# Graph network: gated, filter/core, attention and convolution layers over 200000 edges

A Trainium2 kernel in raw Bass, and a series of changes to it. Each change is traced through the code, then its result is given.

The kernel runs one instruction stream per engine, ordered by hand with the semaphores listed in `NAMES`. The 200000 edges form 1563 tiles of 128, and 1664 steps each pair one tile with one window of 128 destination nodes; `t_row` holds the tile of each step and `w_row` its window. The sync engine loads the 16-wide edge attributes in 13 blocks of 128 tiles, six slots of `x_flat` at a time, and `gate_block` on the vector engine multiplies a slot in place by the weights and sums it into `gate_t`. Tensor engine products of the tile data with the one-hot `sel` then spread sources, destinations and gates over the steps, in four chunks of 416. The layers that follow loop over groups of eight steps: the Pool queue gathers or scatters rows, the tensor engine forms one-hot sums in PSUM, and the scalar and vector engines evacuate them, with a semaphore count at each hand-over.

## The inputs

The reference program's inputs, by name, type and shape:

~~~text
x: float32 [12500, 64]
src: int32 [200000]
dst: int32 [200000]
edge_attr_16: float32 [200000, 16]
edge_attr_64: float32 [200000, 64]
L0_gnn_W_edge: float32 [16, 1]
L0_gnn_b_edge: float32 [1]
L0_gnn_W_node: float32 [64, 64]
L0_gnn_b_node: float32 [64]
L1_gnn_W_filter: float32 [64, 192]
L1_gnn_b_filter: float32 [64]
L1_gnn_gamma_filter: float32 [64]
L1_gnn_beta_filter: float32 [64]
L1_gnn_W_core: float32 [64, 192]
L1_gnn_b_core: float32 [64]
L1_gnn_gamma_core: float32 [64]
L1_gnn_beta_core: float32 [64]
L2_gnn_W: float32 [64, 64]
L2_gnn_a: float32 [128]
L3_gnn_W1: float32 [64, 64]
L3_gnn_b1: float32 [64]
L3_gnn_W2: float32 [64, 64]
L3_gnn_b2: float32 [64]
~~~

## The kernel

This version passes the check below. Parts that the changes do not touch are left out, as marked.

~~~python
from collections import namedtuple
from contextlib import ExitStack
import concourse.bass as bass
from concourse import mybir
ALU = mybir.AluOpType
ACT = mybir.ActivationFunctionType
AX = mybir.AxisListType
F32 = mybir.dt.float32
BF16 = mybir.dt.bfloat16
I32 = mybir.dt.int32
P = 128
N = 12500
E = 200000
D = 64
K16 = 16
W = -(-N // P)
NP = W * P
FULL_W = N // P
TAIL_N = N - FULL_W * P
T = -(-E // P)
FULL_T = E // P
HALF = E - FULL_T * P
TB = -(-T // P)
TAIL_T = FULL_T - (TB - 1) * P
G = 8
PAIR = 2 * G
S = -(-(T + W - 1) // P) * P
SB = S // P
ITER = S // PAIR
SPAD = S + 2 * PAIR
CH = S // 4
NOWHERE = 1 << 20
TRASH = NP
SROWS = NP + P
LANES = 4
WPC = 7
CHUNKS = W // WPC
D1 = D + 1
D2 = D + 2
ZEROS = 195
BIG = 2.0 ** 100
EPS = 1e-5
assert SB == TB and CHUNKS * WPC == W and CHUNKS % 2 == 0 and ITER % 2 == 0 and ITER * PAIR == S and CH <= 512 and SROWS * D1 // P % ZEROS == 0
def build(nc, x, src, dst, ea16, ea64, w_edge, b_edge, w_node, b_node,
          w_filter, b_filter, gamma_f, beta_f, w_core, b_core, gamma_c, beta_c,
          w_att, a_att, w1, b1, w2, b2, out):
    with ExitStack() as ctx:
        def sb(name, shape, dt=F32):
            return ctx.enter_context(nc.sbuf_tensor(name, shape, dt))
        def sem(name):
            return ctx.enter_context(nc.semaphore(name))
        def dram(name, shape, dt=F32):
            return nc.dram_tensor(name, shape, dt, kind="Internal").ap()
# ... lines 54 to 126 left out
        xt_at, xs_at = W * D1 - 2 * WPC * P, W * D1 - 2 * WPC * P - 2 * WPC * D
        xs = [aux_flat[:, xs_at + k * WPC * D:xs_at + (k + 1) * WPC * D].rearrange("p (w f) -> p w f", f=D) for k in range(2)]
        xt = [aux_flat[0:D, xt_at + k * WPC * P:xt_at + (k + 1) * WPC * P] for k in range(2)]
        ps = ctx.enter_context(nc.psum_tensor("ps", [P, 8, 512], F32))
        def region(k, n):
            return ps[:, k // 4, (k % 4) * P:(k % 4) * P + n]
        ps_flat = ps[:, :, :].rearrange("p a b -> p (a b)")
        def regions(bank, n):
            return ps[:, bank:bank + 2, :].rearrange("p c (k f) -> p (c k) f", f=P)[:, :, 0:n]
        def by_bank(ap):
            return ap.rearrange("p (k c) f -> p c k f", c=2)
        src_t = buf_a[:, :, :, :].rearrange("p a b c -> p (a b) c")[:, 0:TB, :].bitcast(I32)
        dst_t = buf_b[:, :, :, :].rearrange("p a b c -> p (a b) c")[:, 0:TB, :].bitcast(I32)
        src_f = buf_c[:, :, :, :].rearrange("p a b c -> p (a b) c")[:, 0:TB, :]
        dst_f = buf_d[:, :, :, :].rearrange("p a b c -> p (a b) c")[:, 0:TB, :]
        gate_t = aux[:, :, :].rearrange("p a b -> p (a b)")[:, 0:TB * P].rearrange("p (b e) -> p b e", e=P)
        t_row = aux[:, :, :].rearrange("p a b -> p (a b)")[:, TB * P:TB * P + S]
        w_row = aux[:, :, :].rearrange("p a b -> p (a b)")[:, TB * P + S:TB * P + 2 * S]
        scr_i = rows[:, :, :, :].rearrange("p a b c -> p (a b c)").bitcast(I32)
        step_i = acc_flat[:, 0:S].bitcast(I32)
        step_f = acc_flat[:, S:2 * S]
        junk = acc_flat[:, 2 * S:3 * S]
        EB = P * K16
        sel = tab_flat[:, 0:TB * CH].rearrange("p (b s) -> p b s", s=CH)
        x_flat = tab_flat
        tab_d = tab_flat[:, 0:W * D].rearrange("p (w f) -> p w f", f=D)
        scratch = tab_flat[:, W * D:2 * W * D].rearrange("p (w f) -> p w f", f=D)
        stage = buf_a[:, :, :, :].rearrange("p a b c -> p (a b) c")
        NAMES = """pool_turn consts_made iotas_made tiles_clean tiles_loaded weights_loaded bias_loaded x_clean x_loaded
            ea_loaded0 ea_loaded1 ea_clean dve key_ready keyrow_made tcol_ready trow_made trow_copied sel_made sel_used steps_made gate_lin gate_done
            wt_made wt_copied wa_made fill_ready fill0 fill1 fill2 fill3
            node_in node_xs node_xt node_xtc node_out node_evac stage_full stage_free tab_stored
            l0_src l0_srow l0_og l0_s l0_idxf l0_b l0_bc l0_out l0_outc l0_sfree l0_done l0_dve lanes_done lane_in0 lane_in1 lane_in2 lane_in3 lane_again
            l1_idx l1_gfree l1_o l1_t l1_tc l1_ys l1_y l1_sq l1_yv l1_s1 l1_s2 l1_yfree l1_ybank e_turn e0 e1 e2 e3 ys0 ys1 l1_got0 l1_got1
            stat_done bn_ready bn_made bn_copied
            lb_y0 lb_y1 lb_y2 lb_y3 lb_z lb_zfree lb_o lb_min bn_rows lb_exp lb_dve lb_msg lb_made lb_out lb_accfree lb_acc
            ln_var ln_std
            l2_idx l2_got0 l2_got1 l2_nm l2_mask l2_max l2_maskfree l2_mx l2_hst0 l2_hst1 l2_hfree
            mx_done l2b_h0 l2b_h1 l2b_h2 l2b_h3 l2b_hfree l2b_o l2b_t l2b_tc l2b_s l2b_arg l2b_exp l2b_dve l2b_ow l2b_o32 l2b_out l2b_accfree l2b_acc
            elu_in elu_out gcn_in0 gcn_in1 gcn_st0 gcn_st1
            g0_idx g0_got0 g0_got1 g0_o g0_out g0_accfree g0_gfree g0_acc
            g1_idx g1_got0 g1_got1 g1_o g1_out g1_accfree g1_gfree g1_acc
            result_ready result_stored""".split()
        s = namedtuple("Semaphores", NAMES)(*[sem(n) for n in NAMES])
        fill = [s.fill0, s.fill1, s.fill2, s.fill3]
        y_in = [s.lb_y0, s.lb_y1, s.lb_y2, s.lb_y3]
# ... lines 173 to 175 left out
        def bc(ap, shape):
            return ap.to_broadcast(shape)
        def step_slice(t, g):
            return t[:, bass.ds(g * G, G)]
        def step_col(t, g, u):
            return t[:, bass.ds(g * G + u, 1)]
        def load8(engine, table, g, top):
            _, v = nc.values_load_multi_w_load_instructions(
                table[:, bass.ds(g * G, G)], engines=(engine,), min_val=0, max_val=top,
                skip_runtime_bounds_check_because="the table's entries are clamped to it")
            return v
        def load1(engine, table, g, top):
            _, v = nc.values_load_multi_w_load_instructions(
                table[:, bass.ds(g * G, 1)], engines=(engine,), min_val=0, max_val=top,
                skip_runtime_bounds_check_because="the table's entries are clamped to it")
            return v[0]
        def one_hot(engine, to, g):
            return engine.tensor_tensor(to, bc(iota[:, :].unsqueeze(1), [P, G, P]),
                                        bc(step_slice(dst_s, g).unsqueeze(2), [P, G, P]), ALU.is_equal)
        def window(t, w, n, start=0):
            return t[:, bass.ds(w, 1), start:start + n].rearrange("p a b -> p (a b)")
        block = ctx.enter_context(nc.Block())
        WN, WC, WF, WA = 0, D, 4 * D, 7 * D
        TN, TS, TE, TA, T1 = 0, D, 5 * D, 7 * D, 7 * D + D2
        a2 = sb("a2", [D, 2])
        w12 = sb("w12", [D, 2, D])
        @block.sync
        def _(sp):
            sp.wait_ge(s.tiles_clean, 2)
            body = (TB - 1) * P * P
            for tile, arr in ((src_t, src), (dst_t, dst)):
                sp.dma_start(tile[:, 0:TB - 1, :], arr[0:body].rearrange("(b t e) -> t b e", t=P, e=P)).then_inc(s.tiles_loaded, 16)
                sp.dma_start(tile[0:TAIL_T, TB - 1, :],
                             arr[body:FULL_T * P].rearrange("(t e) -> t e", e=P)).then_inc(s.tiles_loaded, 16)
                sp.dma_start(tile[TAIL_T:TAIL_T + 1, TB - 1, P - HALF:P],
                             arr[FULL_T * P:E].rearrange("(a e) -> a e", a=1)).then_inc(s.tiles_loaded, 16)
            sp.dma_start(we_bc[:, :], w_edge.rearrange("k a -> (a k)").partition_broadcast(P)).then_inc(s.weights_loaded, 16)
            sp.dma_start(be_c[:, :], b_edge.partition_broadcast(P)).then_inc(s.weights_loaded, 16)
            def load_ea(b, slot, done):
                view = x_flat[:, slot * EB:(slot + 1) * EB]
                if b < TB - 1:
                    sp.dma_start(view, ea16[b * P * P:(b + 1) * P * P, :].rearrange("(t e) k -> t (e k)", e=P)).then_inc(done, 16)
                else:
                    sp.dma_start(view[0:TAIL_T, :], ea16[b * P * P:FULL_T * P, :].rearrange("(t e) k -> t (e k)", e=P)).then_inc(done, 16)
                    sp.dma_start(view[TAIL_T:TAIL_T + 1, (P - HALF) * K16:EB],
                                 ea16[FULL_T * P:E, :].rearrange("(a e) k -> a (e k)", a=1)).then_inc(done, 16)
            for b in range(6):
                load_ea(b, b, s.ea_loaded0)
            sp.dma_start(wsm[0:D, WN:WN + D], w_node).then_inc(s.weights_loaded, 16)
            sp.dma_start(wsm[0:D, WC:WC + 3 * D], w_core).then_inc(s.weights_loaded, 16)
            sp.dma_start(wsm[0:D, WF:WF + 3 * D], w_filter).then_inc(s.weights_loaded, 16)
            sp.dma_start(wsm[0:D, WA:WA + D], w_att).then_inc(s.weights_loaded, 16)
            with nc.allow_non_contiguous_dma(reason="128 single elements, once"):
                sp.dma_start(a2[:, :], a_att.rearrange("(k d) -> d k", k=2)).then_inc(s.weights_loaded, 16)
            sp.dma_start(w12[:, 0, :], w1).then_inc(s.weights_loaded, 16)
            sp.dma_start(w12[:, 1, :], w2).then_inc(s.weights_loaded, 16)
            sp.dma_start(bias0[:, :], b_node.partition_broadcast(P)).then_inc(s.bias_loaded, 16)
            sp.dma_start(bias_d[:, 0:D], b_core.partition_broadcast(P)).then_inc(s.bias_loaded, 16)
            sp.dma_start(bias_d[:, D:2 * D], b_filter.partition_broadcast(P)).then_inc(s.bias_loaded, 16)
            sp.dma_start(bias3[:, 0, :], b1.partition_broadcast(P)).then_inc(s.bias_loaded, 16)
            sp.dma_start(bias3[:, 1, :], b2.partition_broadcast(P)).then_inc(s.bias_loaded, 16)
            for k, (gam, half) in enumerate(((gamma_c, 0), (gamma_f, 1), (beta_c, 0), (beta_f, 1))):
                sp.dma_start(bn_col[half * D:half * D + D, 2 + k // 2:3 + k // 2], gam.rearrange("(d a) -> d a", a=1)).then_inc(s.bias_loaded, 16)
            sp.wait_ge(s.x_clean, 1)
            sp.dma_start(x_n[:, 0:FULL_W, :], x[0:FULL_W * P, :].rearrange("(w p) f -> p w f", p=P)).then_inc(s.x_loaded, 16)
            sp.dma_start(x_n[0:TAIL_N, FULL_W, :], x[FULL_W * P:N, :]).then_inc(s.x_loaded, 16)
            for part, n in ((1, 6), (2, 1)):
                sp.wait_ge(s.ea_clean, part)
                for b in range(n):
                    load_ea(6 * part + b, b, s.ea_loaded1)
            sp.wait_ge(s.lanes_done, 1)
            def lane_rows(k):
                return lane_tab[k][0:NP, :].rearrange("(p w) f -> p w f", p=P)
            tab_l = tab_flat[:, 0:W * D1].rearrange("p (w f) -> p w f", f=D1)
            for k, to in ((0, acc[:, :, :]), (1, aux[:, :, :]), (2, tab_l)):
                sp.dma_start(to, lane_rows(k)).then_inc(lane_in[k], 16)
            sp.wait_ge(s.lane_again, 1)
            sp.dma_start(aux[:, :, :], lane_rows(3)).then_inc(lane_in[3], 16)
            def store_tab(table, n, base):
                with sp.Fori(0, CHUNKS // 2) as i:
                    for k in range(2):
                        c = i * 2 + k
                        sp.wait_ge(s.stage_full, c + (base + 1))
                        sp.dma_start(table.rearrange("(p w) f -> p w f", p=P)[:, bass.ds(c * WPC, WPC), :],
                                     stage[:, WPC * k:WPC * (k + 1), 0:n]).then_inc(s.tab_stored, 16)
                        sp.wait_ge(s.tab_stored, c * 16 + (base + 1) * 16)
                        sp.sem_inc(s.stage_free, 1)
            store_tab(src_tab, 2 * D, 0)
            y_out = [s.ys0, s.ys1]
            def load_edges(g, q):
                starts = load8(mybir.EngineType.SP, row_s, g, E - P)
                for u in range(G):
                    sp.dma_start(ea_s[:, q, u, :], ea64[bass.ds(starts[u], P), :]).then_inc(e_in[q], 16)
            def l1_pair(i, half, first):
                for b in range(2):
                    g = i * 2 + b
                    sp.wait_ge(s.l1_t, g + 1)
                    sp.sem_inc(s.e_turn, 1)
                    load_edges(g + 4, 2 * half + b)
                if not first:
                    for b in range(2):
                        sp.wait_ge(y_out[b], i * 16)
# ... lines 278 to 295 left out
            with sp.Fori(0, ITER // 2) as i:
                for q in range(4):
                    g = i * 4 + q
                    sp.wait_ge(s.lb_zfree, g + 1)
                    sp.dma_start(y_buf[:, q, :, :].rearrange("p u f -> p (u f)"),
                                 y_stash[bass.ds(g, 1), :, :].rearrange("a p f -> (a p) f")).then_inc(y_in[q], 16)
            store_tab(att_tab, D2, CHUNKS)
            got, h_out = [s.l2_got0, s.l2_got1], [s.l2_hst0, s.l2_hst1]
# ... lines 304 to 312 left out
            with sp.Fori(0, ITER // 2) as i:
                for q in range(4):
                    g = i * 4 + q
                    sp.wait_ge(s.l2b_hfree, g + 1)
                    sp.dma_start(l2b_h[q // 2][:, q % 2, :, :].rearrange("p u f -> p (u f)"),
                                 h_stash[bass.ds(g, 1), :, :].rearrange("a p f -> (a p) f")).then_inc(h_in[q], 16)
            for k, (ready, stored) in enumerate(((s.gcn_in0, s.gcn_st0), (s.gcn_in1, s.gcn_st1))):
                sp.wait_ge(ready, 1)
# ... lines 321 to 326 left out
        def _(pool):
            pool.memset(zeros[:, :], 0.0).then_inc(s.fill_ready, 1)
            pool.memset(src_t, 0).then_inc(s.tiles_clean, 1)
            pool.memset(dst_t, NOWHERE).then_inc(s.tiles_clean, 1)
            pool.iota(step_i, [[1, S]], base=0, channel_multiplier=0).then_inc(s.iotas_made, 1)
            pool.iota(scr_i[:, 0:TB], [[P, TB]], base=0, channel_multiplier=1).then_inc(s.iotas_made, 1)
            pool.memset(x_n[:, FULL_W, :], 0.0).then_inc(s.x_clean, 1)
            pool.wait_ge(s.fill_ready, 1)
            runs = SROWS * D1 // P // ZEROS
# ... lines 336 to 338 left out
            with pool.Fori(0, ITER) as i:
                for b in range(2):
# ... lines 341 to 343 left out
                    for u in range(G):
# ... lines 345 to 347 left out
                        pool.indirect_dma_start(lane_tab[k][:, :], bass.IndirectOffsetOnAxis(ap=idx[:, b, u:u + 1], axis=0),
                                                rows[:, b, u, 0:D1], None, compute_op=ALU.add).then_inc(fill[k], 16)
            for k in range(LANES):
                pool.wait_ge(fill[k], 16 + 64 * ITER)
            pool.sem_inc(s.lanes_done, 1)
            def gathers(table, n, to, idx_ready, turn, free, got):
                with pool.Fori(0, ITER) as i:
                    for b in range(2):
                        pool.wait_ge(idx_ready, i * 2 + b + 1)
                        pool.sem_inc(turn, 1)
                        pool.wait_ge(free, i * 2 + b + 1)
                        pool.sem_inc(turn, 1)
                        for u in range(G):
                            pool.indirect_dma_start(to[:, b, u, 0:n], None, table[:, :],
                                                    bass.IndirectOffsetOnAxis(ap=idx[:, b, u:u + 1], axis=0)).then_inc(got[b], 16)
            pool.wait_ge(s.tab_stored, CHUNKS * 16)
            gathers(src_tab, 2 * D, buf_b, s.l1_idx, s.pool_turn, s.l1_gfree, [s.l1_got0, s.l1_got1])
# ... lines 365 to 384 left out
        def _(act):
            act.wait_ge(s.weights_loaded, 16 * 9)
            act.wait_ge(s.gate_lin, 1)
            act.activation(gate_t, gate_t, ACT.Sigmoid, bias=be_c[:, 0:1]).then_inc(s.gate_done, 1)
# ... lines 389 to 394 left out
            def node_copies(base, view):
                def x_copy(c, k):
                    act.activation(xs[k], view[:, bass.ds(c * WPC, WPC), :], ACT.Copy).then_inc(s.node_xs, 1)
                def xt_copy(c, k):
                    act.wait_ge(s.node_xt, c + (base + 1))
                    act.wait_ge(s.node_out, c + (base + 1))
                    act.activation(xt[k], ps[0:D, 2 * k:2 * k + 2, :].rearrange("p a b -> p (a b)")[:, 0:WPC * P],
                                   ACT.Copy).then_inc(s.node_xtc, 1)
# ... lines 403 to 412 left out
            def l0_gates_copy(g, b):
                act.wait_ge(s.l0_b, g + 1)
                act.activation(buf_d[:, b, :, :], regions(2 * b, P), ACT.Copy).then_inc(s.l0_bc, 1)
            def l0_rows_copy(g, b):
                act.wait_ge(s.l0_out, g + 1)
                act.wait_ge(s.l0_idxf, g + 1)
                act.wait_ge(s.l0_done, g + 1)
                act.activation(idx[:, b, :], idxf[:, b, :], ACT.Copy)
                act.activation(rows[:, b, :, 0:D1], regions(4 + 2 * b, D1), ACT.Copy).then_inc(s.l0_outc, 1)
# ... lines 422 to 430 left out
            def std(n):
                act.wait_ge(s.ln_var, n)
                act.activation(col_b[:, :], col_a[:, :], ACT.Sqrt).then_inc(s.ln_std, 1)
            def indices(ready, got):
                for b in range(2):
                    act.activation(idx[:, b, :], src_s[:, b * G:b * G + G], ACT.Copy).then_inc(ready, 1)
            def next_indices(i, b, ready, got):
                act.wait_ge(got[b], i * (G * 16) + G * 16)
                act.activation(idx[:, b, :], src_s[:, bass.ds(i * PAIR + (PAIR + b * G), G)], ACT.Copy).then_inc(ready, 1)
            std(1)
            act.wait_ge(s.node_in, 3)
# ... lines 442 to 444 left out
            def l1_copies(g, b):
                act.wait_ge(s.l1_t, g + 1)
                act.activation(buf_d[:, b, :, :].rearrange("p u f -> p (u f)"), ps[:, b, :].bitcast(BF16), ACT.Copy)
                act.activation(buf_a[:, b, 0:4, :].rearrange("p u f -> p (u f)"), ps[:, 2 + b, :], ACT.Copy).then_inc(s.l1_tc, 1)
# ... lines 449 to 479 left out
            def l2b_copies(i, half):
                for b in range(2):
                    act.wait_ge(s.l2b_t, i * 2 + (b + 1))
                    act.activation(ot_b[:, b, :, :].rearrange("p u f -> p (u f)"), ps[:, b, :].bitcast(BF16), ACT.Copy).then_inc(s.l2b_tc, 1)
            def l2b_hots(i, half, later):
                for b in range(2):
                    if later:
                        act.wait_ge(s.l2b_out, i * 2 + (b - 1))
                    act.activation(l2b_hot[half][:, b, :, :], ob4[:, 2 * half + b, :, :], ACT.Copy).then_inc(s.l2b_o32, 1)
            def l2b_turn(i, half, later):
                act.wait_ge(s.l2b_arg, i + 1)
                act.activation(ex[:, :, :], tmp_c[:, 2:4, :], ACT.Exp).then_inc(s.l2b_exp, 1)
                l2b_copies(i + 1, 1 - half)
                l2b_hots(i + 1, 1 - half, later)
# ... lines 494 to 524 left out
        def _(pe):
            pe.wait_ge(s.consts_made, 1)
            pe.wait_ge(s.key_ready, 1)
            for b in range(TB):
                last = pe.matmul(region(b, P), bc(key[:, b:b + 1], [P, P]), ident[:, :], start=True, stop=True)
            last.then_inc(s.keyrow_made, 1)
            pe.wait_ge(s.weights_loaded, 16 * 9)
            i64 = ident[0:D, 0:D]
            wps = ps[:, 6, :]
            for at, frm in ((TN, WN), (TS, WC + D), (TS + D, WF + D), (TS + 2 * D, WC), (TS + 3 * D, WF),
                            (TE, WC + 2 * D), (TE + D, WF + 2 * D)):
                pe.matmul(wps[0:D, at:at + D], wsm[0:D, frm:frm + D], i64, start=True, stop=True)
            for at, frm in ((TN, WN), (TS, WC + D), (TS + D, WF + D), (TS + 2 * D, WC), (TS + 3 * D, WF),
                            (TE, WC + 2 * D), (TE + D, WF + 2 * D)):
                pe.matmul(wps[D:P, at:at + D], wsm[0:D, frm:frm + D], i64, start=True, stop=True)
            pe.matmul(ps[0:D, 7, 0:D], wsm[0:D, WA:WA + D], i64, start=True, stop=True).then_inc(s.wt_made, 1)
            pe.wait_ge(s.wt_copied, 3)
            pe.matmul(ps[0:D, 7, D:D2], xt[1][0:D, 0:D], a2[:, :], start=True, stop=True).then_inc(s.wa_made, 1)
            pe.wait_ge(s.wt_copied, 4)
            pe.wait_ge(s.tcol_ready, 1)
            for b in range(SB):
                last = pe.matmul(region(16 + b, P), bc(t_col[:, b:b + 1], [P, P]), ident[:, :], start=True, stop=True)
            last.then_inc(s.trow_made, 1)
            pe.wait_ge(s.trow_copied, 1)
            pe.wait_ge(s.gate_done, 1)
            with pe.Fori(0, 4) as c:
                pe.wait_ge(s.sel_made, c + 1)
                for k, t in enumerate((src_f, dst_f, gate_t)):
                    for b in range(TB):
                        last = pe.matmul(ps[:, k, 0:CH], t[:, b, :], sel[:, b, :], start=(b == 0), stop=(b == TB - 1))
                last.then_inc(s.sel_used, 1)
            pe.sem_inc(s.node_out, 2)
            def node_product(base, rhs, n, per_bank):
                def transposes(c, k):
                    pe.wait_ge(s.node_xs, c + (base + 1))
                    for w in range(WPC):
                        last = pe.matmul(region(8 * k + w, P)[0:D, :], xs[k][:, w, :], ident[:, :], start=True, stop=True)
                    last.then_inc(s.node_xt, 1)
                def products(c, k):
                    pe.wait_ge(s.node_xtc, c + (base + 1))
                    pe.wait_ge(s.node_evac, c + (base + (1 if per_bank == 4 else 2)))
                    bank = 4 + (2 * k if per_bank == 4 else 0)
                    for w in range(WPC):
                        at = (w % per_bank) * (512 // per_bank)
                        last = pe.matmul(ps[:, bank + w // per_bank, at:at + n], xt[k][:, w * P:w * P + P], rhs, start=True, stop=True)
                    last.then_inc(s.node_out, 1)
                transposes(0, 0)
                with pe.Fori(0, CHUNKS // 2 - 1) as i:
                    for k in range(2):
                        transposes(i * 2 + (k + 1), 1 - k)
                        products(i * 2 + k, k)
                transposes(CHUNKS - 1, 1)
                for k in range(2):
                    products(CHUNKS - 2 + k, k)
# ... lines 579 to 583 left out
            def l0_rows(g, b):
                pe.wait_ge(s.l0_src, g + 1)
                pe.wait_ge(s.l0_bc, g + 1)
                for u in range(G):
                    last = pe.matmul(region(8 * b + u, P), bc(srcg[:, b, u:u + 1], [P, P]), ident[:, :], start=True, stop=True)
                last.then_inc(s.l0_srow, 1)
            def l0_gates(g, b):
                pe.wait_ge(s.l0_og, g + 1)
                pe.wait_ge(s.l0_s, g + 1)
                for u in range(G):
                    last = pe.matmul(region(8 * b + u, P), buf_a[:, b, u, :], buf_b[:, b, u, :], start=True, stop=True)
                last.then_inc(s.l0_b, 1)
            def l0_sums(g, b):
                ws = load8(mybir.EngineType.PE, win_s, g, W - 1)
                pe.wait_ge(s.l0_bc, g + 3)
                pe.wait_ge(s.l0_outc, g + 1)
                for u in range(G):
                    o = 16 + 8 * b + u
                    pe.matmul(region(o, D1)[:, D:D1], buf_b[:, b, u, :], step_col(valid_s, g, u), start=True, stop=True)
                    last = pe.matmul(region(o, D), buf_d[:, b, u, :], window(tab, ws[u], D), start=True, stop=True)
                last.then_inc(s.l0_out, 1)
                pe.sem_inc(s.l0_sfree, 1)
            def l0_next(g, b):
                l0_rows(g, b)
                l0_sums(g - 1, 1 - b)
                l0_gates(g, b)
# ... lines 610 to 656 left out
            def add_group(left, right, g, b, bank, n):
                for c in range(2):
                    pe.matmul(ps[:, bank + c, :].rearrange("p (k f) -> p k f", f=P)[:, :, 0:n], zero_b[:, :],
                              bc(ident_b[:, 0:n].unsqueeze(1), [P, 4, n]), start=True, stop=False, skip_group_check=True)
                rel = load8(mybir.EngineType.PE, rel_s, g, (G - 1) * P)
                for u in range(G):
                    last = pe.matmul(ps_flat[:, bass.ds(rel[u] + bank * 512, n)], left[:, b, u, :], right[:, b, u, 0:n],
                                     start=False, stop=True, skip_group_check=True)
                return last
            def aggregate(left, right, n, left_ready, right_ready, free, done):
                with pe.Fori(0, ITER) as i:
                    for b in range(2):
                        g = i * 2 + b
                        pe.wait_ge(left_ready, g + 1)
                        pe.wait_ge(right_ready[b], i * (G * 16) + G * 16)
                        pe.wait_ge(free, g + 1)
                        add_group(left, right, g, b, 2 * b, n).then_inc(done, 1)
# ... lines 674 to 694 left out
            def l2b_transposes(g, q):
                pe.wait_ge(s.l2b_o, g + 1)
                for u in range(G):
                    last = pe.transpose(ps[:, q % 2, :].bitcast(BF16)[:, u * P:u * P + P], ob4[:, q, u, :], ident_b[:, :])
                last.then_inc(s.l2b_t, 1)
            def l2b_targets(g, b):
                ws = load8(mybir.EngineType.PE, win_s, g, W - 1)
                pe.wait_ge(s.l2b_tc, g + 1)
                for u in range(G):
                    last = pe.matmul(ps[:, 2, 6 * (b * G + u):6 * (b * G + u) + 6], ot_b[:, b, u, :], window(sums_b, ws[u], 6), start=True, stop=True)
                last.then_inc(s.l2b_s, 1)
            def l2b_sums(g, half, b):
                pe.wait_ge(s.l2b_o32, g + 1)
                pe.wait_ge(s.l2b_ow, g + 1)
                pe.wait_ge(s.l2b_accfree, g + 1)
                add_group(l2b_hot[half], l2b_rows[half], g, b, 4 + 2 * b, D1).then_inc(s.l2b_out, 1)
            def l2b_turn(i, half):
                for b in range(2):
                    l2b_transposes(i * 2 + (b + 2), 2 * (1 - half) + b)
                l2b_sums(i * 2, half, 0)
                for b in range(2):
                    l2b_targets(i * 2 + (b + 2), b)
                l2b_sums(i * 2 + 1, half, 1)
# ... lines 718 to 734 left out
        def _(dve):
            count = [0]
            def link(ins):
                count[0] += 1
                ins.then_inc(s.dve, 1)
                dve.wait_ge(s.dve, count[0])
            dve.wait_ge(s.iotas_made, 2)
            link(dve.tensor_copy(step_f, step_i))
            link(dve.tensor_copy(ids[:, :], scr_i[:, 0:TB]))
# ... lines 744 to 746 left out
            link(dve.tensor_scalar(below[:, :], iota[:, :], ids[:, 0:1], None, ALU.is_lt))
            link(dve.tensor_scalar(trash[:, :], ids[:, 0:1], float(TRASH), None, ALU.add))
            link(dve.memset(ones[:, :], 1.0))
            link(dve.memset(zero_b[:, :], 0.0))
# ... lines 751 to 754 left out
            link(dve.memset(rel_s[:, S:SPAD], 0))
            dve.sem_inc(s.consts_made, 1)
            dve.wait_ge(s.tiles_loaded, 96)
            link(dve.tensor_copy(src_f, src_t))
            link(dve.tensor_scalar(src_t, src_t, P.bit_length() - 1, None, ALU.arith_shift_right))
            window_f = junk.rearrange("p (b e) -> p b e", e=P)
            link(dve.tensor_copy(window_f, src_t))
            link(dve.tensor_scalar(src_f, src_f, float(W), None, ALU.mult))
            link(dve.scalar_tensor_tensor(src_f, window_f, float(1 - P * W), src_f, ALU.mult, ALU.add))
            link(dve.tensor_copy(dst_f, dst_t))
            link(dve.tensor_reduce(last_i[:, :], dst_t, AX.X, ALU.max))
            link(dve.tensor_scalar(last_i[:, :], last_i[:, :], 7, None, ALU.arith_shift_right))
            link(dve.tensor_copy(key[:, :], last_i[:, :]))
            dve.tensor_tensor(key[:, :], key[:, :], ids[:, :], ALU.add).then_inc(s.key_ready, 1)
            dve.wait_ge(s.keyrow_made, 1)
            key_row = ps[:, 0:4, :].rearrange("p a b -> p (a b)")[:, 0:TB * P]
            for c in range(SB):
                link(dve.tensor_scalar(junk, key_row, ids[:, c:c + 1], None, ALU.is_lt, ALU.add, accum_out=t_col[:, c:c + 1]))
            dve.sem_inc(s.tcol_ready, 1)
            dve.wait_ge(s.weights_loaded, 16 * 9)
            def gate_block(b, slot):
                v = x_flat[:, slot * EB:(slot + 1) * EB].rearrange("p (e k) -> p e k", k=K16)
                link(dve.tensor_tensor(v, v, bc(we_bc[:, :].unsqueeze(1), [P, P, K16]), ALU.mult))
                link(dve.tensor_reduce(gate_t[:, b, :], v, AX.X, ALU.add))
            dve.wait_ge(s.ea_loaded0, 16 * 6)
            for b in range(6):
                gate_block(b, b)
            dve.sem_inc(s.ea_clean, 1)
            dve.wait_ge(s.ea_loaded1, 16 * 6)
            for b in range(6):
                gate_block(6 + b, b)
            link(dve.memset(x_flat[:, 0:EB], 0.0))
            dve.sem_inc(s.ea_clean, 1)
            dve.wait_ge(s.ea_loaded1, 16 * 8)
            gate_block(12, 0)
            dve.sem_inc(s.gate_lin, 1)
            dve.wait_ge(s.trow_made, 1)
            trow_ps = ps[:, 4:8, :].rearrange("p a b -> p (a b)")[:, 0:S]
            link(dve.tensor_copy(t_row, trow_ps))
            link(dve.tensor_tensor(w_row, step_f, t_row, ALU.subtract))
            link(dve.tensor_scalar(win_s[:, 0:S], w_row[0:1, :], float(W - 1), None, ALU.min))
            link(dve.tensor_scalar(row_s[:, 0:S], t_row[32:33, :], float(P), float(E - P), ALU.mult, ALU.min))
            link(dve.tensor_scalar(junk, w_row, float(W - 1), float(P), ALU.min, ALU.mult))
            w_grp = junk.rearrange("p (a u) -> p a u", u=G)
            link(dve.tensor_tensor(rel_s[:, 0:S].rearrange("p (a u) -> p a u", u=G), w_grp[64:65],
                                   bc(w_grp[64:65, :, 0:1], [1, S // G, G]), ALU.subtract))
            dve.sem_inc(s.trow_copied, 1)
            dve.sem_inc(s.sel_used, 1)
            with dve.Fori(0, 4) as c:
                at = bass.ds(c * CH, CH)
                for b in range(TB):
                    last = dve.tensor_scalar(sel[:, b, :], t_row[:, at], ids[:, b:b + 1], None, ALU.is_equal)
                last.then_inc(s.sel_made, 1)
                dve.wait_ge(s.sel_used, c + 2)
                dve.tensor_copy(src_s[:, at], ps[:, 0, 0:CH])
                dve.scalar_tensor_tensor(dst_s[:, at], w_row[:, at], -float(P), ps[:, 1, 0:CH], ALU.mult, ALU.add)
                dve.tensor_copy(gate_s[:, at], ps[:, 2, 0:CH]).then_inc(s.steps_made, 1)
                dve.wait_ge(s.steps_made, c + 1)
            link(dve.tensor_scalar(valid_s[:, 0:S], dst_s[:, 0:S], 0.0, None, ALU.is_ge))
            link(dve.scalar_tensor_tensor(valid_s[:, 0:S], dst_s[:, 0:S], float(P), valid_s[:, 0:S], ALU.is_lt, ALU.mult))
            dve.wait_ge(s.bias_loaded, 16 * 9)
            dve.wait_ge(s.x_loaded, 32)
            dve.wait_ge(s.wt_copied, 4)
            dve.sem_inc(s.node_in, 1)
            def products(per_bank, k0, k1, k):
                n = 512 // per_bank
                b0 = 4 + (2 * k if per_bank == 4 else 0) + k0 // per_bank
                return ps[:, b0:b0 + 1, 0:(k1 - k0) * n].rearrange("p a (w f) -> p (a w) f", f=n)
            def chunks(base, evacuate):
                with dve.Fori(0, CHUNKS // 2) as i:
                    for k in range(2):
                        dve.wait_ge(s.node_out, i * 2 + (base + k + 3))
                        evacuate(i * 2 + k, k)
                dve.wait_ge(s.node_evac, base + CHUNKS + 2)
            def to_tab0(c, k):
                for k0, k1 in ((0, 4), (4, 7)):
                    last = dve.tensor_tensor(tab[:, bass.ds(c * WPC + k0, k1 - k0), 0:D], products(4, k0, k1, k)[:, :, 0:D],
                                             bc(bias0[:, :].unsqueeze(1), [P, k1 - k0, D]), ALU.add)
                last.then_inc(s.node_evac, 1)
# ... lines 834 to 839 left out
            with dve.Fori(0, ITER) as i:
                for b in range(2):
# ... lines 842 to 849 left out
                    dve.tensor_tensor(buf_b[:, b, :, :], regions(2 * b, P), bc(srcg[:, b, :].unsqueeze(2), [P, G, P]),
                                      ALU.is_equal).then_inc(s.l0_s, 1)
                    dve.wait_ge(s.l0_s, g + 1)
                    k = 0
                    def chain(ins):
                        nonlocal k
                        k += 1
                        ins.then_inc(s.l0_dve, 1)
                        dve.wait_ge(s.l0_dve, i * (2 * KL0) + (b * KL0 + k))
# ... lines 859 to 866 left out
            def norm(t, n):
                link(dve.tensor_reduce(col_a[:, :], t, AX.X, ALU.add))
                link(dve.tensor_scalar(col_a[:, :], col_a[:, :], 1.0 / D, None, ALU.mult))
                link(dve.tensor_tensor(t, t, bc(col_a[:, :].unsqueeze(2), [P, W, D]), ALU.subtract))
                link(dve.tensor_tensor(scratch, t, t, ALU.mult))
                link(dve.tensor_reduce(col_a[:, :], scratch, AX.X, ALU.add))
                dve.tensor_scalar(col_a[:, :], col_a[:, :], 1.0 / D, EPS, ALU.mult, ALU.add).then_inc(s.ln_var, 1)
                dve.wait_ge(s.ln_std, n)
                link(dve.reciprocal(col_b[:, :], col_b[:, :]))
                link(dve.tensor_tensor(x_n[:, :, :], t, bc(col_b[:, :].unsqueeze(2), [P, W, D]), ALU.mult))
# ... lines 877 to 948 left out
            link(dve.tensor_tensor(var, var, scale, ALU.subtract))
            dve.tensor_scalar(var, var, 0.0, EPS, ALU.max, ALU.add).then_inc(s.bn_ready, 1)
            dve.wait_ge(s.bn_made, 1)
            link(dve.reciprocal(var, std))
# ... lines 953 to 958 left out
            def add_windows(g, bank, w0, n, order):
                a = acc_w[:, bass.ds(w0, G), 0:n]
                dve.wait_ge(order, g + 1)
                return dve.tensor_tensor(a, a, regions(bank, n), ALU.add).then_inc(order, 1)
            dve.wait_ge(s.l1_yfree, 2 * ITER + 2)
            for half in range(2):
# ... lines 965 to 969 left out
            def lb_add(g, q):
                w0 = load1(mybir.EngineType.DVE, win_s, g, W - 1)
                dve.wait_ge(s.lb_out, g + 1)
                add_windows(g, 2 * q, w0, D1, s.lb_acc)
                dve.wait_ge(s.lb_acc, g + 2)
                dve.sem_inc(s.lb_accfree, 1)
            def lb_pair(i, half, first):
                for b in range(2):
                    g = i * 2 + b
                    dve.wait_ge(s.lb_z, g * 2 + 2)
                    dve.wait_ge(s.lb_made, g + 3)
                    dve.tensor_scalar(buf_b[:, b, :, :], z_buf[:, 2 * half + b, :, :], 88.0, None, ALU.min).then_inc(s.lb_min, 1)
                if not first:
                    for b in range(2):
# ... lines 984 to 986 left out
                for b in range(2):
                    g = i * 2 + b
                    z = z_buf[:, 2 * half + b, :, 0:D]
                    dve.wait_ge(s.lb_exp, g * 3 + 3)
                    dve.tensor_tensor(z, z, buf_b[:, b, :, 0:D], ALU.max).then_inc(s.lb_dve, 1)
                for b in range(2):
                    g = i * 2 + b
# ... lines 994 to 1026 left out
            with dve.Fori(0, ITER) as i:
# ... lines 1028 to 1032 left out
                for b in range(2):
                    g = i * 2 + b
                    ws = load8(mybir.EngineType.DVE, win_s, g, W - 1)
                    dve.wait_ge(s.l2_mask, g + 1)
                    dve.tensor_reduce(tmp_c[:, b, :], regions(2 * b, P), AX.X, ALU.max).then_inc(s.l2_max, 1)
                    dve.wait_ge(s.l2_max, g + 1)
                    dve.sem_inc(s.l2_maskfree, 1)
                    for u in range(G):
                        m = mx[:, bass.ds(ws[u], 1)]
                        dve.wait_ge(s.l2_mx, g * G + (u + 1))
                        dve.tensor_tensor(m, m, tmp_c[:, b, u:u + 1], ALU.max).then_inc(s.l2_mx, 1)
            dve.wait_ge(s.l2_mx, S + 1)
            sc, mxc = sums[:, :, 0:1].rearrange("p w a -> p (w a)"), sums[:, :, 1:2].rearrange("p w a -> p (w a)")
# ... lines 1046 to 1060 left out
            def l2b_scores(i, half, turn):
                k = 0
                def chain(ins):
                    nonlocal k
                    k += 1
                    ins.then_inc(s.l2b_dve, 1)
                    dve.wait_ge(s.l2b_dve, i * KL2 + k)
# ... lines 1068 to 1077 left out
                chain(dve.tensor_tensor(score, score, st[:, :, 1:2].rearrange("p v a -> p (v a)"), ALU.subtract))
                dve.tensor_scalar(tmp_c[:, 2:4, :].rearrange("p b u -> p (b u)"), score, 0.0, None, ALU.min).then_inc(s.l2b_arg, 1)
                assert k == KL2
            def l2b_add(g, b):
                w0 = load1(mybir.EngineType.DVE, win_s, g, W - 1)
                dve.wait_ge(s.l2b_out, g + 3)
                add_windows(g, 4 + 2 * b, w0, D1, s.l2b_acc)
                dve.wait_ge(s.l2b_acc, g + 2)
                dve.sem_inc(s.l2b_accfree, 1)
            def l2b_pair(i, half, turn, first, last):
                l2b_scores(i, half, turn)
                if not last:
# ... lines 1090 to 1115 left out
            link(dve.tensor_tensor(sums_d, sums_d, bc(col_b[:, :].unsqueeze(2), [P, W, D]), ALU.mult))
            dve.tensor_scalar(scratch, sums_d, 0.0, None, ALU.min).then_inc(s.elu_in, 1)
            link(dve.scalar_tensor_tensor(sums_d, sums_d, 0.0, x_n[:, :, :], ALU.max, ALU.add))
            dve.wait_ge(s.elu_out, 1)
            link(dve.scalar_tensor_tensor(sums_d, scratch, -1.0, sums_d, ALU.add, ALU.add))
            norm(sums_d, 3)
            dinv = mx[:, :]
            dve.tensor_scalar(col_a[:, :], deg[:, :], 1.0, None, ALU.max).then_inc(s.ln_var, 1)
            dve.wait_ge(s.ln_std, 4)
            link(dve.reciprocal(col_b[:, :], col_b[:, :]))
# ... lines 1126 to 1129 left out
            def to_acc(c, k, conv):
                for k0, k1 in ((0, 4), (4, 7)):
                    last = dve.tensor_tensor(acc[:, bass.ds(c * WPC + k0, k1 - k0), 0:D], products(4, k0, k1, k)[:, :, 0:D],
                                             bc(bias3[:, conv:conv + 1, :], [P, k1 - k0, D]), ALU.add)
                last.then_inc(s.node_evac, 1)
# ... lines 1135 to 1167 left out
_INS = ['x', 'src', 'dst', 'edge_attr_16', 'edge_attr_64', 'L0_gnn_W_edge', 'L0_gnn_b_edge', 'L0_gnn_W_node', 'L0_gnn_b_node',
# ... lines 1169 to 1171 left out
def kernel(**inputs):
# ... lines 1173 to 1178 left out
    for name in _INS:
        a = _np.ascontiguousarray(inputs[name])
        arrays[f"in_{name}_dram"] = a
        args.append(nc.dram_tensor(f"in_{name}_dram", a.shape, _mybir.dt.from_np(a.dtype), kind="ExternalInput").ap())
    out = nc.dram_tensor("out_dram", (N, D), _mybir.dt.float32, kind="ExternalOutput").ap()
# ... lines 1184 to 1187 left out
~~~

## The check

Each version is built for the chip and then run in the instruction-level simulator with its race detector on. The run must end, and the outputs must be finite and agree with the reference within bounds. A version can fail by a data race (a PSUM bank conflict among them), a semaphore race, a deadlock, NaN or inf, wrong values, a read of memory that it has not written, or a refusal by the build. The simulator fills memory that was never written with NaN and refuses most reads of bytes that still belong to an earlier tile.

## Change 1, to the kernel above

~~~diff
--- before.py
+++ after.py
@@ -28,7 +28,8 @@
 SB = S // P
 ITER = S // PAIR
 SPAD = S + 2 * PAIR
-CH = S // 4
+CHUNKS_S = 4
+CH = S // CHUNKS_S
 NOWHERE = 1 << 20
 TRASH = NP
 SROWS = NP + P
@@ -194,6 +195,9 @@
                                         bc(step_slice(dst_s, g).unsqueeze(2), [P, G, P]), ALU.is_equal)
         def window(t, w, n, start=0):
             return t[:, bass.ds(w, 1), start:start + n].rearrange("p a b -> p (a b)")
+        def blocks_of(c):
+            first, last = max(c * CH - (W - 1), 0), c * CH + CH - 1
+            return range(first // P, last // P + 1)
         block = ctx.enter_context(nc.Block())
         WN, WC, WF, WA = 0, D, 4 * D, 7 * D
         TN, TS, TE, TA, T1 = 0, D, 5 * D, 7 * D, 7 * D + D2
@@ -239,10 +243,12 @@
             sp.wait_ge(s.x_clean, 1)
             sp.dma_start(x_n[:, 0:FULL_W, :], x[0:FULL_W * P, :].rearrange("(w p) f -> p w f", p=P)).then_inc(s.x_loaded, 16)
             sp.dma_start(x_n[0:TAIL_N, FULL_W, :], x[FULL_W * P:N, :]).then_inc(s.x_loaded, 16)
-            for part, n in ((1, 6), (2, 1)):
-                sp.wait_ge(s.ea_clean, part)
-                for b in range(n):
-                    load_ea(6 * part + b, b, s.ea_loaded1)
+            for half in range(2):
+                sp.wait_ge(s.ea_clean, half + 1)
+                for b in range(3):
+                    load_ea(6 + 3 * half + b, 3 * half + b, s.ea_loaded1)
+            sp.wait_ge(s.ea_clean, 3)
+            load_ea(12, 0, s.ea_loaded1)
             sp.wait_ge(s.lanes_done, 1)
             def lane_rows(k):
                 return lane_tab[k][0:NP, :].rearrange("(p w) f -> p w f", p=P)
@@ -547,18 +553,19 @@
             last.then_inc(s.trow_made, 1)
             pe.wait_ge(s.trow_copied, 1)
             pe.wait_ge(s.gate_done, 1)
-            with pe.Fori(0, 4) as c:
+            for c in range(CHUNKS_S):
+                blocks = blocks_of(c)
                 pe.wait_ge(s.sel_made, c + 1)
                 for k, t in enumerate((src_f, dst_f, gate_t)):
-                    for b in range(TB):
-                        last = pe.matmul(ps[:, k, 0:CH], t[:, b, :], sel[:, b, :], start=(b == 0), stop=(b == TB - 1))
+                    for n, b in enumerate(blocks):
+                        last = pe.matmul(ps[:, k, 0:CH], t[:, b, :], sel[:, n, :], start=(n == 0), stop=(n == len(blocks) - 1))
                 last.then_inc(s.sel_used, 1)
             pe.sem_inc(s.node_out, 2)
             def node_product(base, rhs, n, per_bank):
                 def transposes(c, k):
                     pe.wait_ge(s.node_xs, c + (base + 1))
                     for w in range(WPC):
-                        last = pe.matmul(region(8 * k + w, P)[0:D, :], xs[k][:, w, :], ident[:, :], start=True, stop=True)
+                        last = pe.transpose(region(8 * k + w, P)[0:D, :], xs[k][:, w, :], ident[:, :])
                     last.then_inc(s.node_xt, 1)
                 def products(c, k):
                     pe.wait_ge(s.node_xtc, c + (base + 1))
@@ -779,12 +786,16 @@
             dve.wait_ge(s.ea_loaded0, 16 * 6)
             for b in range(6):
                 gate_block(b, b)
-            dve.sem_inc(s.ea_clean, 1)
-            dve.wait_ge(s.ea_loaded1, 16 * 6)
-            for b in range(6):
+                if b % 3 == 2:
+                    dve.sem_inc(s.ea_clean, 1)
+            dve.wait_ge(s.ea_loaded1, 16 * 3)
+            for b in range(3):
                 gate_block(6 + b, b)
             link(dve.memset(x_flat[:, 0:EB], 0.0))
             dve.sem_inc(s.ea_clean, 1)
+            dve.wait_ge(s.ea_loaded1, 16 * 6)
+            for b in range(3, 6):
+                gate_block(6 + b, b)
             dve.wait_ge(s.ea_loaded1, 16 * 8)
             gate_block(12, 0)
             dve.sem_inc(s.gate_lin, 1)
@@ -800,10 +811,10 @@
                                    bc(w_grp[64:65, :, 0:1], [1, S // G, G]), ALU.subtract))
             dve.sem_inc(s.trow_copied, 1)
             dve.sem_inc(s.sel_used, 1)
-            with dve.Fori(0, 4) as c:
-                at = bass.ds(c * CH, CH)
-                for b in range(TB):
-                    last = dve.tensor_scalar(sel[:, b, :], t_row[:, at], ids[:, b:b + 1], None, ALU.is_equal)
+            for c in range(CHUNKS_S):
+                at = slice(c * CH, (c + 1) * CH)
+                for n, b in enumerate(blocks_of(c)):
+                    last = dve.tensor_scalar(sel[:, n, :], t_row[:, at], ids[:, b:b + 1], None, ALU.is_equal)
                 last.then_inc(s.sel_made, 1)
                 dve.wait_ge(s.sel_used, c + 2)
                 dve.tensor_copy(src_s[:, at], ps[:, 0, 0:CH])
~~~

The change loads and gates edge blocks 6 to 11 in two groups of three, unrolls the selection loops over only the blocks from `blocks_of(c)`, and issues the `xs` products as `pe.transpose`. Two things are to be checked: whether each count awaited on `ea_loaded1` proves that the particular blocks gated next have landed, and whether `blocks_of(c)` covers every tile index that `t_row` holds in chunk `c`.

The vector engine increments `ea_clean` after `gate_block(2, 2)` and again after `gate_block(5, 5)`, and only then reaches `dve.wait_ge(s.ea_loaded1, 16 * 3)`. Both releases are given by then, so the sync engine can have six loads in flight, blocks 6 to 11 into slots 0 to 5, each adding 16 to one semaphore. The Trainium skill (DMA: Bandwidth & Descriptors) states that DMAs in flight on a shared semaphore fill each other's counts. So 48 can come partly from slots 3 to 5 while slot 0, 1 or 2, which is gated next, still lacks data.

The wait for `16 * 6` has the same fault, because the third `ea_clean` lets block 12's two loads add to it; it stands later in the stream.

At step s, `t_row` counts tiles whose number plus last window, at most 97, is below s. It lies between s - 97 and s and stops at 1562. With `CH` 416, `blocks_of` gives blocks 0-3, 2-6, 5-9 and 8-12, which covers it. The count of 48 is what breaks.

Verdict: it fails with a semaphore race.

Result: the version failed with a semaphore race.

~~~text
SemaphoreRace: DVE (I-5978) waits for semaphore $110 ea_loaded1 >= 48, which can be met by SP (I-87) (incremented it to 16), SP (I-88) (incremented it to 32), SP (I-89) (incremented it to 48) and also by SP (I-91) (incremented it to 64), SP (I-92) (incremented it to 80), SP (I-93) (incremented it to 96): on hardware the wait may pass after either.
~~~

## Change 2, to the kernel above

~~~diff
--- before.py
+++ after.py
@@ -558,7 +558,7 @@
                 def transposes(c, k):
                     pe.wait_ge(s.node_xs, c + (base + 1))
                     for w in range(WPC):
-                        last = pe.matmul(region(8 * k + w, P)[0:D, :], xs[k][:, w, :], ident[:, :], start=True, stop=True)
+                        last = pe.transpose(region(8 * k + w, P)[0:D, :], xs[k][:, w, :], ident[:, :])
                     last.then_inc(s.node_xt, 1)
                 def products(c, k):
                     pe.wait_ge(s.node_xtc, c + (base + 1))
~~~

The change replaces the `pe.matmul` of `xs[k][:, w, :]` with `ident` in `transposes` by a `pe.transpose` with the same operands. Two things are to be checked: whether `pe.transpose` leaves in `region(8 * k + w, P)[0:D, :]` the float32 values that `xt_copy` expects, and whether the `node_xt` increment on the last transpose still follows all `WPC` writes.

The old line formed `xs[k][:, w, :]` transposed times `ident`, turning 128 partitions by 64 columns into 64 by 128. The Trainium skill (TensorE: Matmul & The Clock Gate) describes a transpose as a MATMUL in transpose mode with data and identity as operands, so shape and orientation agree. The Trainium skill (PSUM — Partial Sum Buffer) says that a transpose writes its input dtype uncast. The data are float32 and `ps` is `F32`, so each element fills its own word. Seven slices of 128 columns occupy banks 0 and 1 for `k` 0, or 2 and 3 for `k` 1; `products` uses banks 4 to 7 with `start=True`, so no open sum is touched.

After `for w in range(WPC)`, `last` is the seventh transpose, and it carries the `node_xt` increment. Matmuls complete in program order, so that increment proves all seven writes. `xt_copy` awaits `c + (base + 1)` before reading columns `0:WPC * P`, 896 of them. Each call still adds one: 1 + 12 + 1 = 14 for the 14 chunks.

Verdict: it passes the check.

Result: the version passed the check.

## Change 3, on top of change 2

~~~diff
--- before.py
+++ after.py
@@ -28,7 +28,8 @@
 SB = S // P
 ITER = S // PAIR
 SPAD = S + 2 * PAIR
-CH = S // 4
+CHUNKS_S = 4
+CH = S // CHUNKS_S
 NOWHERE = 1 << 20
 TRASH = NP
 SROWS = NP + P
@@ -152,7 +153,7 @@
         tab_d = tab_flat[:, 0:W * D].rearrange("p (w f) -> p w f", f=D)
         scratch = tab_flat[:, W * D:2 * W * D].rearrange("p (w f) -> p w f", f=D)
         stage = buf_a[:, :, :, :].rearrange("p a b c -> p (a b) c")
-        NAMES = """pool_turn consts_made iotas_made tiles_clean tiles_loaded weights_loaded bias_loaded x_clean x_loaded
+        NAMES = """pe_turn pool_turn consts_made iotas_made tiles_clean tiles_loaded weights_loaded bias_loaded x_clean x_loaded
             ea_loaded0 ea_loaded1 ea_clean dve key_ready keyrow_made tcol_ready trow_made trow_copied sel_made sel_used steps_made gate_lin gate_done
             wt_made wt_copied wa_made fill_ready fill0 fill1 fill2 fill3
             node_in node_xs node_xt node_xtc node_out node_evac stage_full stage_free tab_stored
@@ -194,6 +195,9 @@
                                         bc(step_slice(dst_s, g).unsqueeze(2), [P, G, P]), ALU.is_equal)
         def window(t, w, n, start=0):
             return t[:, bass.ds(w, 1), start:start + n].rearrange("p a b -> p (a b)")
+        def blocks_of(c):
+            first, last = max(c * CH - (W - 1), 0), c * CH + CH - 1
+            return range(first // P, last // P + 1)
         block = ctx.enter_context(nc.Block())
         WN, WC, WF, WA = 0, D, 4 * D, 7 * D
         TN, TS, TE, TA, T1 = 0, D, 5 * D, 7 * D, 7 * D + D2
@@ -239,10 +243,12 @@
             sp.wait_ge(s.x_clean, 1)
             sp.dma_start(x_n[:, 0:FULL_W, :], x[0:FULL_W * P, :].rearrange("(w p) f -> p w f", p=P)).then_inc(s.x_loaded, 16)
             sp.dma_start(x_n[0:TAIL_N, FULL_W, :], x[FULL_W * P:N, :]).then_inc(s.x_loaded, 16)
-            for part, n in ((1, 6), (2, 1)):
-                sp.wait_ge(s.ea_clean, part)
-                for b in range(n):
-                    load_ea(6 * part + b, b, s.ea_loaded1)
+            for half in range(2):
+                sp.wait_ge(s.ea_clean, half + 1)
+                for b in range(3):
+                    load_ea(6 + 3 * half + b, 3 * half + b, s.ea_loaded1)
+            sp.wait_ge(s.ea_clean, 3)
+            load_ea(12, 0, s.ea_loaded1)
             sp.wait_ge(s.lanes_done, 1)
             def lane_rows(k):
                 return lane_tab[k][0:NP, :].rearrange("(p w) f -> p w f", p=P)
@@ -547,16 +553,18 @@
             last.then_inc(s.trow_made, 1)
             pe.wait_ge(s.trow_copied, 1)
             pe.wait_ge(s.gate_done, 1)
-            with pe.Fori(0, 4) as c:
+            for c in range(CHUNKS_S):
+                blocks = blocks_of(c)
                 pe.wait_ge(s.sel_made, c + 1)
                 for k, t in enumerate((src_f, dst_f, gate_t)):
-                    for b in range(TB):
-                        last = pe.matmul(ps[:, k, 0:CH], t[:, b, :], sel[:, b, :], start=(b == 0), stop=(b == TB - 1))
+                    for n, b in enumerate(blocks):
+                        last = pe.matmul(ps[:, k, 0:CH], t[:, b, :], sel[:, n, :], start=(n == 0), stop=(n == len(blocks) - 1))
                 last.then_inc(s.sel_used, 1)
             pe.sem_inc(s.node_out, 2)
             def node_product(base, rhs, n, per_bank):
                 def transposes(c, k):
                     pe.wait_ge(s.node_xs, c + (base + 1))
+                    pe.sem_inc(s.pe_turn, 1)
                     for w in range(WPC):
                         last = pe.transpose(region(8 * k + w, P)[0:D, :], xs[k][:, w, :], ident[:, :])
                     last.then_inc(s.node_xt, 1)
@@ -779,12 +787,16 @@
             dve.wait_ge(s.ea_loaded0, 16 * 6)
             for b in range(6):
                 gate_block(b, b)
-            dve.sem_inc(s.ea_clean, 1)
-            dve.wait_ge(s.ea_loaded1, 16 * 6)
-            for b in range(6):
+                if b % 3 == 2:
+                    dve.sem_inc(s.ea_clean, 1)
+            dve.wait_ge(s.ea_loaded1, 16 * 3)
+            for b in range(3):
                 gate_block(6 + b, b)
             link(dve.memset(x_flat[:, 0:EB], 0.0))
             dve.sem_inc(s.ea_clean, 1)
+            dve.wait_ge(s.ea_loaded1, 16 * 6)
+            for b in range(3, 6):
+                gate_block(6 + b, b)
             dve.wait_ge(s.ea_loaded1, 16 * 8)
             gate_block(12, 0)
             dve.sem_inc(s.gate_lin, 1)
@@ -800,10 +812,10 @@
                                    bc(w_grp[64:65, :, 0:1], [1, S // G, G]), ALU.subtract))
             dve.sem_inc(s.trow_copied, 1)
             dve.sem_inc(s.sel_used, 1)
-            with dve.Fori(0, 4) as c:
-                at = bass.ds(c * CH, CH)
-                for b in range(TB):
-                    last = dve.tensor_scalar(sel[:, b, :], t_row[:, at], ids[:, b:b + 1], None, ALU.is_equal)
+            for c in range(CHUNKS_S):
+                at = slice(c * CH, (c + 1) * CH)
+                for n, b in enumerate(blocks_of(c)):
+                    last = dve.tensor_scalar(sel[:, n, :], t_row[:, at], ids[:, b:b + 1], None, ALU.is_equal)
                 last.then_inc(s.sel_made, 1)
                 dve.wait_ge(s.sel_used, c + 2)
                 dve.tensor_copy(src_s[:, at], ps[:, 0, 0:CH])
~~~

The change loads and gates edge blocks 6 to 11 in two groups of three, unrolls the selection loops over only the blocks from `blocks_of(c)`, and adds a `pe_turn` increment in `transposes`. Two things are to be checked: whether `blocks_of(c)` covers every tile index that `t_row` holds in chunk `c`, and whether each count awaited on `ea_loaded1` proves that the blocks gated next have landed.

A tile's key is its number plus its last window, `dst` shifted right by 7, which is at most 97; padding filled with `NOWHERE` keeps the last half tile and the spare ones from being counted. At step s, `t_row` is therefore at least the smaller of s - 97 and 1562, and at most s. The four chunks of 416 steps hold tiles 0-415, 319-831, 735-1247 and 1151-1562. `blocks_of` returns blocks 0-3, 2-6, 5-9 and 8-12, so every tile index finds its block.

`ea_clean` is raised after the third and the sixth of the first six blocks, both ahead of `dve.wait_ge(s.ea_loaded1, 16 * 3)`. The sync engine may then have blocks 6-8 and 9-11 in flight together, six loads adding 96 to one semaphore. Each DMA is split over engines that finish independently, so 48 may include increments from slots 3 to 5 while slots 0 to 2 are incomplete.

`gate_block(6 + b, b)` then reads a slot not proven loaded. The later wait for 96 is open to block 12's two loads likewise, but the wait for 48 comes first.

Verdict: it fails with a semaphore race.

Result: the version failed with a semaphore race.

~~~text
SemaphoreRace: DVE (I-5998) waits for semaphore $111 ea_loaded1 >= 48, which can be met by SP (I-87) (incremented it to 16), SP (I-88) (incremented it to 32), SP (I-89) (incremented it to 48) and also by SP (I-91) (incremented it to 64), SP (I-92) (incremented it to 80), SP (I-93) (incremented it to 96): on hardware the wait may pass after either.
~~~

## Change 4, to the kernel above

~~~diff
--- before.py
+++ after.py
@@ -779,9 +779,10 @@
             dve.wait_ge(s.ea_loaded0, 16 * 6)
             for b in range(6):
                 gate_block(b, b)
-            dve.sem_inc(s.ea_clean, 1)
-            dve.wait_ge(s.ea_loaded1, 16 * 6)
-            for b in range(6):
+                if b % 3 == 2:
+                    dve.sem_inc(s.ea_clean, 1)
+            dve.wait_ge(s.ea_loaded1, 16 * 3)
+            for b in range(3):
                 gate_block(6 + b, b)
             link(dve.memset(x_flat[:, 0:EB], 0.0))
             dve.sem_inc(s.ea_clean, 1)
~~~

The change makes the vector engine increment `ea_clean` after the third and the sixth of the first six blocks, wait for `16 * 3` on `ea_loaded1`, and gate three blocks there instead of six. Two things are to be checked: whether every block of `gate_t` is written before `gate_lin`, and whether `load_ea` on the sync engine refills each slot of `x_flat` only after `gate_block` has finished with it.

Ahead of `dve.sem_inc(s.gate_lin, 1)` the vector engine now calls `gate_block` for blocks 0 to 5, 6 to 8 and 12, ten of the 13. Blocks 9, 10 and 11 of `gate_t` are not among them, yet `act.activation(gate_t, gate_t, ACT.Sigmoid` covers all 13. That is a fault, but its read waits for `gate_lin`, after every load and gate.

On the sync engine, `for part, n in ((1, 6), (2, 1))` still issues all six loads after `sp.wait_ge(s.ea_clean, part)` with `part` 1. That count is now reached after `gate_block(2, 2)`; `link` proves slots 0, 1 and 2 finished and nothing beyond. Blocks 6 to 8 go into those slots safely.

The fourth load writes block 9 into slot 3, columns 6144 to 8191 of `x_flat`. The vector engine's next work is `gate_block(3, 3)`, which multiplies the same columns in place and then sums them. The release precedes that multiply, so nothing orders the load after it. Slots 4 and 5 are exposed likewise; slot 3 is met first, and the two writers race.

Verdict: it fails with a data race.

Result: the version failed with a data race.

~~~text
RaceCondition: Single-core race (core 0)
WRITE(tab) without proper synchronization with prior op WRITE(tab) which is DVE instruction #46, but this WRITE is only synchronized with DVE instructions through #45. The current op is SDMA packets on HWDGE queue of SP (qSPDynamicHW) engines 0,1,2,3,4,5,6,7,8,9,10,11,12,13,14,15 (#35 on engine 0).
Prior Instruction I-5951 : DVE TensorTensor out=[dt.float32@tab_set+6144:[[12544, 128], [1, 2048]]] in=[dt.float32@tab_set+6144:[[12544, 128], [1, 2048]], dt.float32@we_bc_set:[[16, 128], [0, 128], [1, 16]]] op=AluOpType.mult  update:S[dve]++1
[cut]
~~~
